# A change to a kernel

A Trainium2 kernel in raw Bass. Each change is traced through the code before it is run; then its result is given, and at the end why.

## The inputs

From the reference program:

~~~python
kernel_name = 'mk_decoder_postln_d1_seqx_r4_7e9924'
~~~

The reference program's inputs, by name, type and shape:

~~~text
x: float32 [4, 1024, 256]
ctx_1024: float32 [4, 77, 256]
L0_attn_w_q: float32 [256, 256]
L0_attn_w_k: float32 [256, 256]
L0_attn_w_v: float32 [256, 256]
L0_attn_w_o: float32 [256, 256]
L0_xattn_Wq: float32 [256, 256]
L0_xattn_bq: float32 [256]
L0_xattn_Wk: float32 [256, 256]
L0_xattn_bk: float32 [256]
L0_xattn_Wv: float32 [256, 256]
L0_xattn_bv: float32 [256]
L0_ffn_gate_w: float32 [256, 8]
L0_ffn_gate_b: float32 [8]
L0_ffn_w1: float32 [8, 256, 1024]
L0_ffn_b1: float32 [8, 1024]
L0_ffn_w2: float32 [8, 1024, 256]
L0_ffn_b2: float32 [8, 256]
~~~

## The kernel

This version passes the check below. Parts that the changes do not touch are left out, as marked.

~~~python
from contextlib import ExitStack
import numpy as np
import concourse.bass as bass
from concourse import mybir
F32, BF16 = mybir.dt.float32, mybir.dt.bfloat16
I32, U32 = mybir.dt.int32, mybir.dt.uint32
ALU, ACT, AX = mybir.AluOpType, mybir.ActivationFunctionType, mybir.AxisListType
P = 128
B, S, D = 4, 1024, 256
C = 77
CP = 96
H, HD = 16, 16
NE, F = 8, 1024
KD = D // P
TB = S // P
NT = B * TB
FT = F // P
NH = B * H
EPS = 1e-5
BETA = D ** -0.5
STACK = 6 * HD
FULL = STACK + 3
ROWS_E = B * S + P
# ... lines 24 to 28 left out
PER = H // KD
# ... lines 30 to 32 left out
class Ticks:
    def __init__(self, sem, per=0, by=1, credit=0):
        self.sem, self.per, self.by, self.credit = sem, per, by, credit
    def value(self, it, k):
        return it * (self.per * self.by) + (k + self.credit) * self.by
    def wait(self, eng, it, k):
# ... lines 39 to 41 left out
        eng.wait_ge(self.sem, v)
def settle(eng, sem):
    eng.sem_inc(sem, 1)
def build_program(nc, x, xT, wqT, wkT, wvT, woT, ctxT, cWqT, cbq, cWk, cbk, cWv, cbv,
                  gate_w, gate_b, w1, b1T, w2, b2, eye, lower, steps, out):
    g = Shared()
    g.x, g.xT, g.wqT, g.wkT, g.wvT, g.woT = x, xT, wqT, wkT, wvT, woT
# ... lines 49 to 53 left out
    with ExitStack() as st:
        def sb(n, s, d=F32): return st.enter_context(nc.sbuf_tensor(n, s, d))
        def sem(n, **kw): return Ticks(st.enter_context(nc.semaphore(n)), **kw)
        g.ident = sb("ident", [P, P])
        g.below = sb("below", [P, P])
        g.ones = sb("ones", [P, P])
        g.step_c = sb("step_c", [P, steps.shape[1]])
        g.run = sb("run", [P, NE])
# ... lines 62 to 78 left out
        at = 0
        for name, n in (("iota8", NE), ("region", NE), ("tiles", FFN_TILES), ("token", NT),
                        ("pads", NE + SPARE), ("anew", NE * (TB + 1))):
            g.col[name] = slice(at, at + n)
            at += n
        stream(nc, g)
def stream(nc, g):
# ... lines 86 to 92 left out
    RING = 4
    HALF = S // 2
    SCALE = float(HD) ** -0.5
    VW = 32
    GROUPS = 8
# ... lines 98 to 111 left out
    GATE = slice(D, D + NE)
    RANK = [slice(D + NE + i * TB * NE, D + NE + (i + 1) * TB * NE) for i in range(2)]
    Q_ROWS, K_ROWS = "lmh", "hml"
# ... lines 115 to 131 left out
    def feeds(p):
        turn, s = divmod(p, TURN)
        return (0, 3).index(s) if turn == TURNS - 1 and s in (0, 3) else None
    def in_pa(n):
        return n >= 2 * (PAIRS - LEAD) + 2
    def group(b, i):
        c, m = (i // 4, i // 2 % 2) if b else (i // 2 % 2, i // 4)
        return c, m, i % 2
    def nth(b, i):
        return (b - 1) * TB + i + 1
    with ExitStack() as st:
        def sb(n, s, d=F32): return st.enter_context(nc.sbuf_tensor(n, s, d))
        def ps(n, s, d=F32): return st.enter_context(nc.psum_tensor(n, s, d))
        def sem(n): return st.enter_context(nc.semaphore(n))
        q_dram = nc.dram_tensor("q_parts", [NH, 3 * HD, S], BF16).ap()
        k_dram = nc.dram_tensor("k_parts", [NH, 3 * HD, S], BF16).ap()
        o_dram = nc.dram_tensor("attention_out", [NH, P, QC], F32).ap()
        m_dram = nc.dram_tensor("minus_maxima", [NH, 32, P], BF16).ap()
        r_dram = nc.dram_tensor("reciprocals", [NH // PER, P, S // HD], F32).ap()
        def room(at, n):
            return g.arena[:, at:at + n]
        qs = [room(1024 * i, 512).bitcast(BF16)[0:FULL, :] for i in range(RING)]
        ks = [room(1024 * i + 512, 512).bitcast(BF16)[0:FULL, :] for i in range(RING)]
        ex_room = room(4096, 4096)
        ex = ex_room.rearrange("p (n s) -> p n s", n=4)
        v_all = room(8192, 4096).rearrange("p (h t d) -> p h t d", h=2 * H, t=TB)
        part = room(12288, 1536).bitcast(BF16).rearrange("p (w a c) -> p w a c", w=2, a=3)
# ... lines 159 to 162 left out
        w_qk = spaces[0][:, :].rearrange("p (w k d) -> p w k d", w=2, k=KD)
# ... lines 164 to 176 left out
        o_sums = [sb(f"o_sums{i}", [P, S // HD]) for i in range(2)]
# ... lines 178 to 181 left out
        x0 = g.flat[:, 0:KD * S].rearrange("p (k s) -> p k s", k=KD)
        late = [ex_room[:, 768 * i:768 * (i + 1)] for i in range(5)] + [o_rep[:, 0:768]]
        first_part = [part[:, i] for i in range(2)] + [ap.bitcast(BF16).rearrange("p (a c) -> p a c", a=3) for ap in late]
        spare_rows = g.flat[:, KD * S:KD * S + SPARE * PAYLOAD].rearrange("p (e w) -> p e w", w=PAYLOAD)
        pad_rows = [g.flat[:, KD * S + at:KD * S + at + PAYLOAD] for at in range(0, NE * (D - 4), D - 4)]
# ... lines 187 to 217 left out
        full = cum
        b2_sb = sb("b2_sb", [P, NE, D])
        xg = [sb(f"xg{i}", [P, PAYLOAD]) for i in range(XS)]
        y_tag = [sb(f"y_tag{i}", [P, 2], I32) for i in range(TAGS)]
        early_room, late_room = xg[2][:, :], x1[:, :, :].rearrange("p i d -> p (i d)")
        xgT = [sb(f"xgT{i}", [P, KD, P]) for i in range(2)]
        w1_e = g.flat[:, 0:KD * F].rearrange("p (k f) -> p k f", k=KD)
        hT = [spaces[i][:, :].rearrange("p (f t) -> p f t", f=FT) for i in range(2)]
        y = [spaces[2][:, i * D:(i + 1) * D] for i in range(2)]
        xr = g.x2_tiles
        c_stats = spaces[2][:, 512:704].rearrange("p (j s) -> p j s", j=NT)
        c_mv = spaces[2][:, 704:768].rearrange("p (j s) -> p j s", j=NT)
        c_dev, c_rstd = (spaces[2][:, 768 + i * NT:768 + (i + 1) * NT] for i in range(2))
        pa = [ps(f"pa{i}", [P, S]) for i in range(2)]
        pb = [ps(f"pb{i}", [P, HALF]) for i in range(2)]
        po = ps("po", [P, HALF])
        px = ps("px", [P, HALF])
        banks = [px, po, pb[0], pb[1]]
        def score_bank(n, half):
            return pa[n % 2][:, half * HALF:(half + 1) * HALF] if in_pa(n) else pb[half][:, :]
        def ex_of(n):
            return spaces[n % 4 * 2][:, :] if n >= MOVED and n % 4 < 2 else ex[:, n % 4]
        def proj_bank(j):
            return (pb[0] if j == MAIN_PROJ else px)[:, 0:D]
# ... lines 242 to 248 stand in the diff
        loaded = [sem(f"loaded{i}") for i in range(RING)]
        neg_stored = [sem(f"neg_stored{i}") for i in range(2)]
        rows_in = [sem(f"rows_in{i}") for i in range(RING)]
        o_stored = [sem(f"o_stored{i}") for i in range(2)]
        o_back, sums_back = ([sem(f"{n}{i}") for i in range(2)] for n in ("o_back", "sums_back"))
        recs_stored, reps_in = sem("recs_stored"), sem("reps_in")
        x1_in = [sem(f"x1_in{i}") for i in range(XR)]
        x2_out = [sem(f"x2_out{i}") for i in range(B)]
        dump_out, spare_in, pads_in = sem("dump_out"), sem("spare_in"), sem("pads_in")
        first_rows, second_rows = ([sem(f"{n}{i}") for i in range(B)] for n in ("first_rows", "second_rows"))
        first_made, first_h, first_rest, first_m, first_l, first_v = (
            sem(f"first_{n}") for n in ("made", "h", "rest", "m", "l", "v"))
        qk_made, v_made, h_done, v_done, rest_done, m_done, l_done = (
            sem(n) for n in ("qk_made", "v_made", "h_done", "v_done", "rest_done", "m_done", "l_done"))
        weights_mm, weights_made = sem("weights_mm"), sem("weights_made")
        a_done, max_done, b_done, e_done, pv_done = (sem(n) for n in ("a_done", "max_done", "b_done", "e_done", "pv_done"))
        v_ready, neg_split, neg_t, o_out = sem("v_ready"), sem("neg_split"), sem("neg_t"), sem("o_out")
        rec_made, scaled = sem("rec_made"), sem("scaled")
        projected, turned_1, scored, p_turned, crossed, turned_2, gated, ranked = (
            sem(n) for n in ("projected", "turned_1", "scored", "p_turned", "crossed", "turned_2", "gated", "ranked"))
        b_copied, soft_done, p_copied, c_copied, gap_exped = (
            sem(n) for n in ("b_copied", "soft_done", "p_copied", "c_copied", "gap_exped"))
        added, stat_1_done, aggr_1_done, norm_1_done = sem("added"), sem("stat_1"), sem("aggr_1"), sem("norm_1")
        cmax_done, crec_done, mixed, stat_2_done, aggr_2_done, norm_2_done = (
            sem(n) for n in ("cmax", "crec", "mixed", "stat_2", "aggr_2", "norm_2"))
        logits_done, top_done, index_done = sem("logits"), sem("top"), sem("index")
        var_1_done, rstd_1_done, var_2_done, rstd_2_done, reweighted = (
            sem(n) for n in ("var_1", "rstd_1", "var_2", "rstd_2", "reweighted"))
        route = sem("route")
        ROUTE = ["top_f", "hot_0", "hot_1", "both", "gap", "count_0", "count", "rank", "base", "run", "pos", "region",
                 "pick_0", "sum_0", "pick_1", "sum_1", "pos_i", "one_plus", "w_first", "w_second", "token", "weight"]
        set_up, spare_set, pads_set, pads_at = sem("set_up"), sem("spare_set"), sem("pads_set"), sem("pads_at")
        table_1, table_2 = sem("table_1"), sem("table_2")
        TABLE = ["full_i", "shift", "tiles", "cum", "past", "expert", "weighted", "before", "row", "rows_128", "row_at",
                 "expert_at", "left_1", "left_2", "early"]
        TABLE_2 = ["full_i", "shift", "tiles", "late", "cum", "step", "step_last", "step_tiles", "past", "expert", "weighted",
                   "before", "row", "row_0", "rows_128", "row_at", "expert_at"]
        turned_x, half_done, up_done, down_done = (sem(n) for n in ("turned_x", "half_done", "up_done", "down_done"))
        x_taken, relu_done = sem("x_taken"), sem("relu_done")
        w1_copied, kept, raw_done, result_done = sem("w1_copied"), sem("kept"), sem("raw"), sem("result")
        xg_in = [sem(f"xg_in{i}") for i in range(XS)]
        y_out = [sem(f"y_out{i}") for i in range(TAGS)]
        b2_in = sem("b2_in")
        settled_pool, settled_act = sem("settled_pool"), sem("settled_act")
        sums_in = [sem(f"sums_in{n}") for n in range(NG)]
        c_stat, c_aggr, c_var, c_rstd_done, c_normed, out_stored = (
# ... lines 295 to 300 stand in the diff
            top_row = X_ROWS - P if which == 0 else NE - 1
            return eng.value_load(g.table[0:1, which, tile:tile + 1], min_val=0, max_val=top_row)
        def wide(ap, tile_last, n):
            return (ap.rearrange("p (o e) -> p o e", o=1) if tile_last else ap.rearrange("p (t o) -> p t o", o=1)
                    ).to_broadcast([P, n, NE])
        def rows_of(dram, n):
            return dram[n * GT * P:(n + 1) * GT * P, :].rearrange("(p t) d -> p t d", t=GT)
        SET_UP = RING + 7
        def routed(b, name):
            return b * len(ROUTE) + ROUTE.index(name) + 1
        def read_by(p):
            s = p % TURN
            j, before = tile_of(p)
            b = next_batch(p)
            if weights_step(p) is not None:
                return weights_made, weights_step(p) + 1
            if feeds(p) is not None:
                return x_taken, feeds(p) + 1
            if s == 0 and b:
                return rest_done, nth(b, p // TURN % TB)
            if s == 1 and before is not None:
                return c_copied, before + 1
            if s == 2 and j is not None:
                if ranks_step(p) is not None:
                    return route, routed(ranks_step(p), "rank")
                return (logits_done, before + 1) if before is not None else (added, j + 1)
            if s == 3 and b:
                return v_done, nth(b, p // TURN % TB)
            if s >= 4 and j is not None:
                return ((b_copied, j + 1), (soft_done, j + 1), (p_copied, j + 1), (mixed, j + 1))[s - 4]
            return None
        with nc.Block() as block:
# ... lines 333 to 353 stand in the diff
                        sp.wait_ge(b_done, 2 * TB * (i - RING + 1))
                        settle(sp, g.settled_dma)
                    if i % PER == 0:
                        for which in range(2):
                            if b == 0:
# ... lines 359 to 370 stand in the diff
                                 neg_turned[i % 2][:, :]).then_inc(neg_stored[i % 2], 16)
                def load_rows(i):
                    sp.wait_ge(neg_stored[i % 2], 16 * (i // 2 + 1))
                    sp.dma_start(qs[i % RING][STACK:FULL, :], m_dram[i, 0:3 * TB].rearrange("(a t) p -> a (t p)", a=3)
                                 ).then_inc(rows_in[i % RING], 16)
                def store_out(i):
                    sp.wait_ge(o_out, i + 1)
                    sp.dma_start(o_dram[i], o_sb[i % 2][:, :]).then_inc(o_stored[i % 2], 16)
                def load_out(i):
                    n, h = divmod(i, PER)
                    b, k = divmod(n, KD)
                    sp.wait_ge(o_stored[i % 2], 16 * (i // 2 + 1))
                    if i == 0:
                        sp.wait_ge(first_made, GROUPS + TB)
                    if i == H:
                        sp.wait_ge(spare_in, 16)
                    if h == 0 and n >= 2:
                        sp.wait_ge(scaled, n - 1)
                    if h == 0 and b >= 2:
                        sp.wait_ge(projected, TB * (b - 1))
                    settle(sp, g.settled_dma)
                    by_dim = o_dram[i].rearrange("(j c) q -> c j q", j=4)
                    sp.dma_start(g.attn_t[HD * h:HD * (h + 1), b % 2, k, :].rearrange("c (j q) -> c j q", j=4), by_dim[0:HD]
                                 ).then_inc(o_back[n % 2], 16)
                    sp.dma_start(o_sums[n % 2][HD * h:HD * (h + 1), :], by_dim[HD].rearrange("j (x q) -> j x q", x=4)
# ... lines 396 to 399 left out
                def load_reps(n):
# ... lines 401 to 404 left out
                    by_head = r_dram[n].rearrange("(h c) q -> h (c q)", h=PER).rearrange("h (o s) -> h o s", o=1)
                    sp.dma_start(o_rep[:, :], by_head.to_broadcast([PER, HD, S])).then_inc(reps_in, 16)
                def load_x(n):
                    b, c = n // 2 + 1, n % 2
                    if n:
                        sp.wait_ge(v_made, 4 * n)
                        settle(sp, g.settled_dma)
                    for k in range(KD):
                        sp.dma_start(xs[:, k, :], g.xT[k * P:(k + 1) * P, b * S + c * HALF:b * S + (c + 1) * HALF]
                                     ).then_inc(x_next, 16)
                def load_x1(j):
                    if j >= XR:
                        sp.wait_ge(mixed, j - XR + 1)
                        settle(sp, g.settled_dma)
                    sp.dma_start(x1[:, j % XR, :], g.x[j * P:(j + 1) * P, :]).then_inc(x1_in[j % XR], 16)
                def store_x2(j):
                    b, t = divmod(j, TB)
                    sp.wait_ge(norm_2_done, j + 1)
                    sp.dma_start(g.x2_dram[j * P:(j + 1) * P, :], pay[b % 2][:, t, 0:D]).then_inc(x2_out[b], 16)
                def load_w1(n):
                    if n == 0:
                        sp.wait_ge(weights_made, WEIGHTS)
                        settle(sp, g.settled_dma)
                    sp.dma_start(g.w1_sb[:, n // KD, n % KD, :], g.w1[n // KD, n % KD * P:(n % KD + 1) * P, :]
                                 ).then_inc(g.w1_in.sem, 16)
                def load_xg(tile):
                    row = number(sp, tile, 0)
                    if tile >= XS:
                        sp.wait_ge(kept, tile - XS + 1)
# ... lines 434 to 452 stand in the diff
                load_rows(0)
                for i in range(NH):
                    turn, late_half = divmod(i, 2)
                    n, s = divmod(i, PER)
                    if i + 3 < NH:
                        load(i + 3)
                    if late_half and turn % 4 == 3 and (c := turn // 4 + 1) < 2 * (B - 1):
                        load_x(c)
                    if i + 1 < NH:
                        store_neg(i + 1)
                    if n and s == 1:
                        spread_recs(n - 1)
                    if i == NH - 1:
                        sp.wait_ge(v_ready, NH)
                        settle(sp, g.settled_dma)
                        load_w2(sp, 5)
                        sp.wait_ge(b_done, 2 * TB * (NH - 2))
                        settle(sp, g.settled_dma)
                        load_w2(sp, 0)
                        sp.wait_ge(pv_done, MOVED // 2 - 1)
                        settle(sp, g.settled_dma)
                        load_w2(sp, 2)
                    if i:
                        store_out(i - 1)
                    if i + 1 < NH:
                        load_rows(i + 1)
                    if n and s == 1:
                        if n == 1:
                            for m in range(KD):
                                for which in range(2):
                                    sp.wait_ge(first_out[m][which], 96)
# ... lines 484 to 486 left out
                    b = i // H + 1
                    if late_half and b < B:
                        store_group(b, turn % TB)
# ... lines 490 to 494 left out
                    if i == 4:
                        sp.wait_ge(spare_set, 2)
                        rows = NE * ROWS_E
                        sp.dma_start(g.xe_dram[rows:rows + SPARE * P, :].rearrange("(k p) d -> p k d", p=P), spare_rows
# ... lines 499 to 504 left out
                    if H <= i < H + g.w1_loads:
                        load_w1(i - H)
                    if i == H + g.w1_loads:
# ... lines 508 to 519 left out
                    if i == 3 * H + 3:
                        for which in range(2):
                            sp.wait_ge(parts_out[which], 48 * 4 * (B - 1))
                        sp.wait_ge(v_ready, 3 * H)
# ... lines 524 to 532 left out
                spread_recs(NH // PER - 1)
                load_reps(NH // PER - 1)
                for tile in range(FFN_TILES):
                    j = NT - TB + tile - SHIFT
                    if 0 < tile < FFN_TILES - XS:
                        if tile + XS == EARLY:
                            sp.wait_ge(table_2, len(TABLE_2))
                            for b in range(2, B):
                                sp.wait_ge(second_rows[b], 16 * TB)
                            sp.wait_ge(pads_in, 16 * NE)
                        load_xg(tile + XS)
                    if MAIN_PROJ < j < NT - 1:
                        load_x1(j + 1)
                    if MAIN_PROJ < j <= NT:
                        store_x2(j - 1)
                    if tile == TB + SHIFT + 3:
                        sp.wait_ge(pads_set, 1)
                        sp.wait_ge(pads_at, 1)
                        for e in range(NE):
                            row = sp.value_load(pad_i[0:1, e:e + 1], min_val=0, max_val=X_ROWS - P)
                            sp.dma_start(g.xe_dram[bass.ds(row, P), :], pad_rows[e]).then_inc(pads_in, 16)
                for i in range(TAGS):
                    sp.wait_ge(y_out[i], 16 * len(range(i, FFN_TILES, TAGS)))
                for n in range(NG):
                    settle(sp, g.settled_dma)
                    sp.dma_start(xr[:, n * GT:(n + 1) * GT, :], rows_of(g.x2_dram, n)).then_inc(sums_in[n], 16)
            @block.gpsimd
            def _(pool):
# ... lines 561 to 566 stand in the diff
                pool.dma_start(c_bk[:, :], g.cbk).then_inc(cross_in, 16)
                pool.dma_start(c_bq[:, :], g.cbq).then_inc(cross_in, 16)
                pool.dma_start(c_bv[:, :], g.cbv.rearrange("(a n) -> a n", a=1)).then_inc(cross_in, 16)
                pool.wait_ge(set_up, SET_UP)
                def values(i):
                    b = i // H
                    if i >= 2:
                        pool.wait_ge(pv_done, HP * (i - 1))
                    if i == 0:
                        pool.wait_ge(first_v, TB)
                    elif i % H == 0:
                        pool.wait_ge(v_done, TB * b)
                    pool.tensor_tensor(vs[i % 2][:, :, 0:HD], v_all[:, i % (2 * H)], one.rearrange("p (t d) -> p t d", t=TB),
                                       ALU.mult).then_inc(v_ready, 1)
                def split(i):
                    pool.wait_ge(max_done, TB * (i + 1))
                    if i >= 2:
                        pool.wait_ge(neg_t, i - 1)
                    parts = [neg_parts[i % 2][:, TB * a:TB * (a + 1)] for a in range(3)]
                    src = neg[i % 2][:, :]
                    pool.tensor_tensor(parts[0], src, one[:, 0:TB], ALU.mult).then_inc(neg_split, 1)
                    pool.wait_ge(neg_split, 4 * i + 1)
                    pool.tensor_tensor(left[:, :], src, parts[0], ALU.subtract).then_inc(neg_split, 1)
                    pool.wait_ge(neg_split, 4 * i + 2)
                    pool.tensor_tensor(parts[1], left[:, :], one[:, 0:TB], ALU.mult).then_inc(neg_split, 1)
                    pool.wait_ge(neg_split, 4 * i + 3)
                    pool.tensor_tensor(parts[2], left[:, :], parts[1], ALU.subtract).then_inc(neg_split, 1)
                def lower_parts(b, i):
                    which = i % 2
                    n = nth(b, i)
                    pool.wait_ge(rest_done, n)
                    pool.tensor_copy(part[:, which, 1, :], rest[:, n % 2, :]).then_inc(m_done, 1)
                    pool.wait_ge(m_done, n)
                    pool.tensor_tensor(part[:, which, 2, :], rest[:, n % 2, :], part[:, which, 1, :], ALU.subtract
                                       ).then_inc(l_done, 1)
                def scale_heads(n):
                    b, k = divmod(n, KD)
                    pool.wait_ge(o_back[n % 2], 16 * PER * (n // 2 + 1))
# ... lines 605 to 644 left out
                for p in range(PAIRS):
# ... lines 646 to 658 left out
                    n, r = divmod(p, HP * PER)
# ... lines 660 to 663 left out
                    if done >= 0 and s in (2, 3, 5, 6):
                        t = 2 * (2, 3, 5, 6).index(s)
# ... lines 666 to 686 left out
                for tile in range(FFN_TILES):
                    j = NT - TB + tile - SHIFT
                    since = tile - SHIFT
                    if tile == 1:
                        scale_heads(NH // PER - 1)
# ... lines 692 to 714 left out
                for n in range(NG):
                    own = slice(n * GT, (n + 1) * GT)
# ... lines 717 to 721 left out
            def _(pe):
                def whole(out, lhsT, rhs, start, stop):
                    return pe.matmul(out, lhsT, rhs, start=start, stop=stop)
                def quarters(out, lhsT, rhs, start, stop):
                    m = lhsT.shape[1]
                    for at in range(0, m, 32):
                        end = min(at + 32, m)
                        mm = pe.matmul(out[at:end], lhsT[:, at:end], rhs, start=start, stop=stop, tile_position=(0, at))
                    return mm
                def project_qk(product, out, x, cols, m, which):
                    for k in range(KD):
                        mm = product(out[:, :], w_qk[:, which, k, m * P:(m + 1) * P], x[:, k, cols], k == 0, k == KD - 1)
                    return mm
                def project_v(product, out, x, at):
                    for k in range(KD):
                        mm = product(out[:, 0:D], x[:, k, at:at + P], w_v[:, k, :], k == 0, k == KD - 1)
                    return mm
                def cross_weights(i):
# ... lines 740 to 751 left out
                    else:
                        b = i - 2 * KD - 1
                        for k in range(KD):
                            whole(px[0:C, 0:D], c_x[:, k, b * C:(b + 1) * C], c_w[:, 2, k, :], k == 0, False)
                        mm = whole(px[0:C, 0:D], g.ones[0:1, 0:C], c_bv[:, :], False, True)
                    mm.then_inc(weights_mm, 1)
                def proj(j):
# ... lines 759 to 762 left out
                    product = quarters if j <= MAIN_PROJ else whole
# ... lines 764 to 771 left out
                def score(j):
                    pe.wait_ge(b_copied, j + 1)
                    cols = slice(j // TB * C, j // TB * C + C)
                    out = px[:, 0:C]
                    product = quarters if j < MAIN_PROJ else whole
                    for k in range(KD):
                        product(out, turned_b[:, k, :], fold[:, k, cols], k == 0, False)
                    product(out, g.ones[:, :], fold_b[:, cols], False, True).then_inc(scored, 1)
# ... lines 780 to 782 left out
                def cross(j):
                    pe.wait_ge(p_copied, j + 1)
                    product = quarters if j < MAIN_PROJ else whole
# ... lines 786 to 793 left out
                def gate(j):
                    pe.wait_ge(c_copied, j + 1)
                    product = quarters if j < MAIN_GATE else whole
# ... lines 797 to 799 left out
                def ranks(b):
                    pe.wait_ge(route, routed(b, "both"))
                    flat = both[:, :, :].rearrange("p t e -> p (t e)")
                    product = quarters if b < B - 2 else whole
                    product(px[:, RANK[0]], g.below[:, :], flat, True, True)
                    product(px[:, RANK[1]], g.ones[:, :], flat, True, True).then_inc(ranked, 1)
# ... lines 806 to 814 left out
                def side(p):
# ... lines 816 to 827 left out
                    elif s == 0:
                        c, m, which = group(b, turn % TB)
                        pe.wait_ge(x_next, 32 * (2 * (b - 1) + c + 1))
                        project_qk(quarters, px, xs, slice(0, HALF), m, which).then_inc(qk_made, 1)
# ... lines 832 to 849 left out
                def score_max(n):
                    i, t = divmod(n, TB)
                    if t == 0:
                        pe.wait_ge(loaded[i % RING], 96 * (i // RING + 1))
                    if n >= 2:
                        pe.wait_ge(max_done, n - 1)
                    for half in range(2):
                        mm = quarters(pa[n % 2][:, half * HALF:(half + 1) * HALF],
                                      qs[i % RING][0:STACK, t * P:(t + 1) * P],
                                      ks[i % RING][0:STACK, half * HALF:(half + 1) * HALF], True, True)
                    mm.then_inc(a_done, 1)
                def score_exp(n, half):
                    i, t = divmod(n, TB)
                    if t == 0 and half == 0:
                        pe.wait_ge(rows_in[i % RING], 16 * (i // RING + 1))
                    if in_pa(n):
                        pe.wait_ge(max_done, NH * TB - 1 + n % 2)
                        pe.wait_ge(e_done, 2 * n - 3 + half)
                    elif n:
                        pe.wait_ge(e_done, 2 * n - 1 + half)
                    quarters(score_bank(n, half), ks[i % RING][:, t * P:(t + 1) * P],
                             qs[i % RING][:, half * HALF:(half + 1) * HALF], True, True).then_inc(b_done, 1)
                def sums(n):
                    i, t = divmod(n, TB)
                    if t == 0:
                        pe.wait_ge(v_ready, i + 1)
                        if i:
                            pe.wait_ge(o_out, i)
                    pe.wait_ge(e_done, 2 * n + 2)
                    for j in range(4):
                        mm = pe.matmul(po[32 * j:32 * j + VW, 0:QC], vs[i % 2][:, t, :],
                                       ex_of(n)[:, j * QC:(j + 1) * QC], start=t == 0, stop=t == TB - 1,
# ... lines 882 to 891 stand in the diff
                        pe.wait_ge(first_rest, i - 3)
                    project_qk(whole, banks[i % 4], x0, slice(c * HALF, (c + 1) * HALF), m, which).then_inc(first_made, 1)
                pe.wait_ge(v_in, 16)
                for t in range(TB):
                    if t < 4:
                        pe.wait_ge(first_rest, t + 5)
                    else:
                        pe.wait_ge(first_v, t - 3)
                    project_v(whole, banks[t % 4], x0, t * P).then_inc(first_made, 1)
                pe.wait_ge(set_up, SET_UP)
                for n in range(2 * LEAD):
                    score_max(n)
                pe.wait_ge(first_v, TB)
                for p in range(PAIRS):
                    score_exp(2 * p, 0)
                    if p:
                        sums(2 * p - 2)
                    score_exp(2 * p, 1)
                    if p:
                        sums(2 * p - 1)
                    score_exp(2 * p + 1, 0)
                    if p + LEAD < PAIRS:
                        score_max(2 * (p + LEAD))
                    score_exp(2 * p + 1, 1)
                    side(p)
# ... lines 917 to 993 left out
            def _(act):
                def first_high(i):
                    act.wait_ge(first_made, i + 1)
                    act.copy(first_part[i][:, 0, :], banks[i % 4][:, :]).then_inc(first_h, 1)
                def first_middle(i):
                    act.wait_ge(first_rest, i + 1)
                    act.copy(first_part[i][:, 1, :], rest[:, i % 2, :]).then_inc(first_m, 1)
                def take_v(out, b, t, signal):
                    act.copy(v_all[:, b % 2 * H:(b % 2 + 1) * H, t, :], out[:, 0:D].rearrange("p (h d) -> p h d", h=H)
                             ).then_inc(signal, 1)
                def exponentials(n):
                    for half in range(2):
# ... lines 1006 to 1008 left out
                        if n == MOVED and half == 0:
                            act.wait_ge(scaled, NH // PER - 1)
                        act.activation(ex_of(n)[:, half * HALF:(half + 1) * HALF], score_bank(n, half), ACT.Exp,
# ... lines 1012 to 1017 left out
                def high_part(b, i):
                    which = i % 2
                    n = nth(b, i)
                    act.wait_ge(qk_made, n)
                    if n > 2:
                        act.wait_ge(parts_out[which], 48 * ((n - 1) // 2))
                    else:
                        act.wait_ge(first_out[0][which], 96)
                    act.copy(part[:, which, 0, :], px[:, :]).then_inc(h_done, 1)
# ... lines 1027 to 1056 left out
                def behind(p):
                    turn, s = divmod(p, TURN)
                    j, before = tile_of(p)
                    b = next_batch(p)
                    n = weights_step(p)
                    if n is not None:
                        if n < KD:
                            act.wait_ge(weights_mm, n + 1)
                            act.activation(c_k[:, n, :], px[:, 0:B * C], ACT.Identity, bias=c_bk[:, n:n + 1]
                                           ).then_inc(weights_made, 1)
                    elif feeds(p) is not None:
                        copy_x(feeds(p))
                    elif s == 0 and b:
                        high_part(b, turn % TB)
                    elif s == 1 and before is not None:
                        copy_2(before)
                    elif s == 3 and b:
                        i = turn % TB
                        act.wait_ge(v_made, nth(b, i))
                        if i == 0 and b >= 2:
                            act.wait_ge(v_ready, H * (b - 1))
                        take_v(px, b, i, v_done)
                    elif s == 4 and j is not None:
                        copy_1(j)
                    elif s == 6 and j is not None:
                        copy_p(j)
                    if s == 5 and j is not None:
                        soft(j)
# ... lines 1085 to 1095 stand in the diff
                for m in range(KD):
                    for which in range(2):
                        act.wait_ge(first_out[m][which], 96)
                for p in range(PAIRS):
                    exponentials(2 * p)
                    if p and p % HP == 0:
                        take_output(p // HP - 1)
                    exponentials(2 * p + 1)
                    behind(p)
                act.wait_ge(b_done, 2 * NH * TB)
                settle(act, settled_act)
                load_w2(act, 1, halves[1])
                take_output(NH - 1)
                settle(act, settled_act)
                load_w2(act, 3)
                def relu(tile):
                    e = number(act, tile, 1)
                    act.wait_ge(up_done, tile + 1)
                    if tile >= 2:
                        act.wait_ge(down_done, tile - 1)
                    for f in range(FT):
                        ins = act.activation(hT[tile % 2][:, f, :], pH[tile % 2][:, f, :], ACT.Relu,
                                             bias=g.b1_sb[:, bass.ds(e * FT + f, 1)])
                    ins.then_inc(relu_done, 1)
                act.wait_ge(table_1, len(TABLE))
# ... lines 1121 to 1149 left out
            def _(dve):
                def first_remainder(i):
                    dve.wait_ge(first_h, i + 1)
                    if i >= 2:
                        dve.wait_ge(first_l, i - 1)
                    dve.tensor_tensor(rest[:, i % 2, :], banks[i % 4][:, :], first_part[i][:, 0, :], ALU.subtract
                                      ).then_inc(first_rest, 1)
                def first_low(i):
                    dve.wait_ge(first_m, i + 1)
                    dve.tensor_tensor(first_part[i][:, 2, :], rest[:, i % 2, :], first_part[i][:, 1, :], ALU.subtract
                                      ).then_inc(first_l, 1)
                def remainder(b, i):
                    which = i % 2
                    n = nth(b, i)
                    dve.wait_ge(h_done, n)
                    if n > 2:
                        dve.wait_ge(l_done, n - 2)
                    dve.tensor_tensor(rest[:, n % 2, :], px[:, :], part[:, which, 0, :], ALU.subtract).then_inc(rest_done, 1)
# ... lines 1168 to 1187 left out
                def reciprocals(n):
                    dve.wait_ge(sums_back[n % 2], 16 * PER * (n // 2 + 1))
# ... lines 1190 to 1286 left out
                def rows(b):
# ... lines 1288 to 1311 left out
                def tabled_1(name):
                    return TABLE.index(name) + 1
                def tabled_2(name):
                    return TABLE_2.index(name) + 1
                def early_tiles(stage):
# ... lines 1317 to 1320 left out
                    if stage == 0:
# ... lines 1322 to 1329 left out
                        dve.tensor_tensor_scan(cum[:, :], g.ones[:, 0:NE], tiles[:, :], 0.0, ALU.mult, ALU.add).then_inc(table_1, 1)
# ... lines 1331 to 1354 left out
                def late_tiles(stage):
# ... lines 1356 to 1359 left out
                    if stage == 0:
# ... lines 1361 to 1370 left out
                        dve.tensor_tensor_scan(cum[:, :], g.ones[:, 0:NE], tiles[:, :], 0.0, ALU.mult, ALU.add).then_inc(table_2, 1)
# ... lines 1372 to 1402 left out
                def side_taken(p):
# ... lines 1404 to 1438 left out
                    if s == 6:
# ... lines 1440 to 1443 left out
                        if done >= 0 and since == 1:
                            rows(done)
# ... lines 1446 to 1448 left out
                    if turn == TURNS - 3 and s in (1, 4, 5, 6):
                        early_tiles((1, 4, 5, 6).index(s))
                def copy_w1(tile, k, e):
                    if tile:
                        dve.wait_ge((half_done, up_done)[k], tile)
                    dve.tensor_copy(w1_e[:, k], g.w1_sb[:, bass.ds(e, 1), k].rearrange("p e f -> p (e f)")).then_inc(w1_copied, 1)
                dve.memset(g.ones[:, :], 1.0).then_inc(set_up, 1)
                for i in range(2):
                    dve.memset(vs[i][:, :, HD:VW], 1.0).then_inc(set_up, 1)
                    dve.memset(neg_parts[i][:, :], 0.0).then_inc(set_up, 1)
                for i in range(RING):
                    dve.memset(ks[i][STACK:FULL, :], 1.0).then_inc(set_up, 1)
                dve.memset(g.run[:, :], 0.0)
                dve.memset(pr[:, C:CP], 0.0)
                dve.memset(fold_b[:, :], 0.0)
                dve.memset(cv[64:CP, :, :], 0.0).then_inc(g.settled, 1)
                dve.memset(g.neg_half[:, :], -0.5).then_inc(set_up, 1)
                dve.memset(eps[:, :], EPS).then_inc(set_up, 1)
                for i in range(GROUPS):
                    first_remainder(i)
                    if i:
                        first_low(i - 1)
                first_low(GROUPS - 1)
                for i in range(2):
                    dve.memset(pay[i][:, :, D:PAYLOAD], 0.0)
# ... lines 1474 to 1480 stand in the diff
                        maxima(2 * (p + LEAD))
                    if p == PAIRS - 1:
                        g.w1_in.wait(dve, 0, g.w1_loads)
                        e = number(dve, 0, 1)
                        dve.wait_ge(projected, MAIN_PROJ + 1)
                        for k in range(KD):
                            copy_w1(0, k, e)
                    side_taken(p)
                    if p + LEAD < PAIRS:
                        maxima(2 * (p + LEAD) + 1)
                    i, s = divmod(p, HP)
                    if s == 0 and i + 1 < NH:
                        turn_neg(i + 1)
                    n, s = divmod(p, HP * PER)
                    if n and s == HP + 1:
                        reciprocals(n - 1)
                    if p == 8:
                        dve.wait_ge(const_in, 16 * CONSTANTS)
                        dve.wait_ge(spare_set, 1)
                        dve.tensor_copy(spare_rows[:, :, D].bitcast(I32), g.step_c[:, g.col["pads"]][:, NE:NE + SPARE]
                                        ).then_inc(spare_set, 1)
                def keep(tile):
                    dve.wait_ge(xg_in[tile % XS], 16 * (tile // XS + 1))
                    if tile >= TAGS:
                        dve.wait_ge(y_out[tile % TAGS], 16 * (tile // TAGS))
# ... lines 1506 to 1526 left out
                reciprocals(NH // PER - 1)
                dve.wait_ge(b2_in, 16)
                for tile in range(FFN_TILES):
# ... lines 1530 to 1557 left out
                    if tile == 1:
                        dve.wait_ge(scaled, NH // PER)
                        result(0)
                    if tile == SHIFT + 1:
                        positions(B - 2)
                        rows(B - 2)
# ... lines 1564 to 1577 left out
                    if tile == TB + SHIFT + 1:
                        counts(B - 1)
                        positions(B - 1)
                        rows(B - 1)
# ... lines 1582 to 1603 left out
def kernel(**inputs):
# ... lines 1605 to 1617 left out
    arrays = {
        "x": lay(a["x"].reshape(B * S, D)),
        "xT": lay(a["x"].reshape(B * S, D).T),
        "wqT": lay(a["L0_attn_w_q"].T), "wkT": lay(a["L0_attn_w_k"].T),
# ... lines 1622 to 1630 left out
        "eye": np.eye(P, dtype=f32), "lower": np.triu(np.ones((P, P), f32), 1), "steps": steps,
# ... lines 1632 to 1639 left out
~~~

## The check

Each version is built for the chip and then run in the instruction-level simulator with its race detector on. The run must end, and the outputs must be finite and agree with the reference within bounds. A version can fail by a data race, a semaphore race, a deadlock, NaN or inf, wrong values, a read of memory that it has not written, or a refusal by the build. The simulator fills memory that was never written with NaN and refuses most reads of bytes that still belong to an earlier tile. The race detector takes semaphore waits and drains, with what follows from them, as order. Queue order serves between TensorE's matmuls and transposes, except in the row-tile case below; on another engine it does not order a compute instruction's write after an earlier compute instruction's read, whatever the distance. It also counts as data races, when nothing orders them, two engines on one PSUM bank and 32-partition quadrant, reads included; two matmuls from different row tiles of one tiling mode into one bank and quadrant; and two Pool instructions in which different Q7 cores both read or both write the same 16 partitions, the cores being counted from each operand's start partition. A wait on an engine's compute instruction covers its earlier compute instructions. Most reads of SBUF or PSUM bytes last written under another tensor's name are refused, padding included.

## Change 1, to the kernel above

~~~diff
--- before.py
+++ after.py
@@ -242,7 +242,7 @@
         pH = [pa[i][:, :].rearrange("p (f t) -> p f t", f=FT) for i in range(2)]
         pX = [bank[:, 0:D].rearrange("p (k t) -> p k t", k=KD) for bank in (px, px, po)]
         pY = [pb[i][:, 0:D] for i in range(2)]
-        w_in, v_in, x_in, x_next = sem("w_in"), sem("v_in"), [sem(f"x_in{c}") for c in range(2)], sem("x_next")
+        w_in, v_in, x_in, x_next = [sem(f"w_in_{n}") for n in "qk"], sem("v_in"), [sem(f"x_in{c}") for c in range(2)], sem("x_next")
         const_in, cross_in = sem("const_in"), sem("cross_in")
         first_out = [[sem(f"first_out_{n}{m}") for n in "qk"] for m in range(KD)]
         parts_out = [sem(f"parts_out_{n}") for n in "qk"]
@@ -295,6 +295,31 @@
             sem(n) for n in ("c_stat", "c_aggr", "c_var", "c_rstd", "c_normed", "out_stored"))
         def load_w2(eng, e, f=slice(0, FT)):
             eng.dma_start(g.w2_sb[:, e, f], g.w2[e].rearrange("(f p) d -> p f d", p=P)[:, f]).then_inc(g.w2_in.sem, 16)
+        def store_parts(eng, b, i, source, landed):
+            c, m, which = group(b, i)
+            dram, rows = ((q_dram, Q_ROWS), (k_dram, K_ROWS))[which]
+            head = b * H + m * PER
+            for r, name in enumerate(rows):
+                eng.dma_start(dram[head:head + PER, HD * r:HD * (r + 1), c * HALF:(c + 1) * HALF],
+                              source[:, "hml".index(name), :]).then_inc(landed, 16)
+        def store_first(eng, i):
+            c, m, which = group(0, i)
+            eng.wait_ge(first_l, i + 1)
+            store_parts(eng, 0, i, first_part[i], first_out[m][which])
+        def load_parts(eng, i, which):
+            at = 0
+            for n in (3, 2, 1):
+                rows = slice(at, at + HD * n)
+                if which == 0:
+                    eng.dma_start(qs[i % RING][rows, :], q_dram[i, HD * (3 - n):3 * HD]).then_inc(loaded[i % RING], 16)
+                else:
+                    eng.dma_start(ks[i % RING][rows, :], k_dram[i, 0:HD * n]).then_inc(loaded[i % RING], 16)
+                at += HD * n
+        def load_first_x(eng, c, k):
+            eng.dma_start(x0[:, k, c * HALF:(c + 1) * HALF], g.xT[k * P:(k + 1) * P, c * HALF:(c + 1) * HALF]
+                          ).then_inc(x_in[c], 16)
+        def load_w_qk(eng, which):
+            eng.dma_start(w_qk[:, which], (g.wqT, g.wkT)[which].rearrange("(k p) n -> p k n", p=P)).then_inc(w_in[which], 16)
         W2_LOADS = NE + 1
         halves = [slice(i * FT // 2, (i + 1) * FT // 2) for i in range(2)]
         def number(eng, tile, which):
@@ -333,21 +358,12 @@
             @block.sync
             def _(sp):
                 def store_group(b, i):
-                    c, m, which = group(b, i)
-                    dram, rows = ((q_dram, Q_ROWS), (k_dram, K_ROWS))[which]
-                    if b == 0:
-                        sp.wait_ge(first_l, i + 1)
-                        source, landed = first_part[i], first_out[m][which]
-                    else:
-                        n = nth(b, i)
-                        sp.wait_ge(l_done, n)
-                        if n > 2:
-                            sp.wait_ge(parts_out[which], 48 * ((n - 1) // 2))
-                        source, landed = part[:, which], parts_out[which]
-                    head = b * H + m * PER
-                    for r, name in enumerate(rows):
-                        sp.dma_start(dram[head:head + PER, HD * r:HD * (r + 1), c * HALF:(c + 1) * HALF],
-                                     source[:, "hml".index(name), :]).then_inc(landed, 16)
+                    n = nth(b, i)
+                    which = i % 2
+                    sp.wait_ge(l_done, n)
+                    if n > 2:
+                        sp.wait_ge(parts_out[which], 48 * ((n - 1) // 2))
+                    store_parts(sp, b, i, part[:, which], parts_out[which])
                 def load(i):
                     b, m = divmod(i // PER, KD)
                     if i >= RING:
@@ -359,12 +375,8 @@
                                 sp.wait_ge(first_out[m][which], 96)
                             else:
                                 sp.wait_ge(parts_out[which], 48 * (4 * (b - 1) + 3 + m))
-                    at = 0
-                    for n in (3, 2, 1):
-                        rows = slice(at, at + HD * n)
-                        sp.dma_start(qs[i % RING][rows, :], q_dram[i, HD * (3 - n):3 * HD]).then_inc(loaded[i % RING], 16)
-                        sp.dma_start(ks[i % RING][rows, :], k_dram[i, 0:HD * n]).then_inc(loaded[i % RING], 16)
-                        at += HD * n
+                    for which in range(2):
+                        load_parts(sp, i, which)
                 def store_neg(i):
                     sp.wait_ge(neg_t, i + 1)
                     sp.dma_start(m_dram[i].rearrange("c (q r) -> q c r", q=4),
@@ -434,19 +446,17 @@
                         sp.wait_ge(turned_x, tile - XS + 1)
                         settle(sp, g.settled_dma)
                     sp.dma_start(xg[tile % XS][:, :], g.xe_dram[bass.ds(row, P), :]).then_inc(xg_in[tile % XS], 16)
-                for which, w in enumerate((g.wqT, g.wkT)):
-                    sp.dma_start(w_qk[:, which], w.rearrange("(k p) n -> p k n", p=P)).then_inc(w_in, 16)
+                load_w_qk(sp, 0)
                 for c in range(2):
-                    for k in range(KD):
-                        sp.dma_start(x0[:, k, c * HALF:(c + 1) * HALF], g.xT[k * P:(k + 1) * P, c * HALF:(c + 1) * HALF]
-                                     ).then_inc(x_in[c], 16)
+                    load_first_x(sp, c, 0)
                 sp.dma_start(w_v[:, :, :], g.wvT.rearrange("(k p) n -> p k n", p=P)).then_inc(v_in, 16)
-                for i in range(4):
-                    store_group(0, i)
-                load(0)
-                load(1)
-                for i in range(4, GROUPS):
-                    store_group(0, i)
+                for i in range(0, 4, 2):
+                    store_first(sp, i)
+                sp.wait_ge(first_out[0][0], 96)
+                for i in range(2):
+                    load_parts(sp, i, 0)
+                for i in range(4, GROUPS, 2):
+                    store_first(sp, i)
                 load(2)
                 load_x(0)
                 store_neg(0)
@@ -561,6 +571,8 @@
                 one = g.ones[:, :]
                 for c in range(2):
                     pool.wait_ge(x_in[c], 16 * KD)
+                for i in range(1, GROUPS, 2):
+                    store_first(pool, i)
                 pool.dma_start(c_x[:, :, :], g.ctxT.rearrange("(k p) n -> p k n", p=P)).then_inc(cross_in, 16)
                 for i, w in enumerate((g.cWk, g.cWqT, g.cWv)):
                     pool.dma_start(c_w[:, i], w.rearrange("(k p) n -> p k n", p=P)).then_inc(cross_in, 16)
@@ -882,10 +894,14 @@
                                        tile_position=(0, 32 * j))
                     if n % 2:
                         mm.then_inc(pv_done, 1)
-                pe.wait_ge(w_in, 32)
+                pe.wait_ge(set_up, 1)
+                for _ in range(26):
+                    whole(banks[1][:, 0:P], g.ones[:, :], g.ones[:, :], True, True)
                 pe.wait_ge(x_in[0], 16 * KD)
                 for i in range(GROUPS):
                     c, m, which = group(0, i)
+                    if i < 2:
+                        pe.wait_ge(w_in[which], 16)
                     if i == 2:
                         pe.wait_ge(x_in[1], 16 * KD)
                     if i >= 4:
@@ -1085,11 +1101,17 @@
                     done, since = divmod(turn - DELAY, TB)
                     if s == 7 and since == 0 and done >= 1:
                         gap_exp(done - 1)
+                load_first_x(act, 0, 1)
+                load_w_qk(act, 1)
+                load_first_x(act, 1, 1)
                 for i in range(GROUPS):
                     first_high(i)
                     if i:
                         first_middle(i - 1)
                 first_middle(GROUPS - 1)
+                act.wait_ge(first_out[0][1], 96)
+                for i in range(2):
+                    load_parts(act, i, 1)
                 for t in range(TB):
                     act.wait_ge(first_made, GROUPS + t + 1)
                     take_v(banks[t % 4], 0, t, first_v)
@@ -1474,7 +1496,7 @@
                 dve.memset(spare_rows, 0.0).then_inc(spare_set, 1)
                 for n in range(2 * LEAD):
                     maxima(n)
-                    if n == TB + 2:
+                    if n == TB:
                         turn_neg(0)
                 for p in range(PAIRS):
                     if p + LEAD < PAIRS:
~~~

### Trace

1. The diff, hunk by hunk.
 - `w_in` becomes a list of two semaphores, one for q and one for k.
 - New helpers: `store_parts`, `store_first`, `load_parts`, `load_first_x`, `load_w_qk`. They touch `q_dram`, `k_dram`, `qs`, `ks`, `x0`, `w_qk`, `first_out`, `loaded`, `x_in`, `w_in`.
 - `store_group` keeps only the later batches, on SP.
 - `load(i)` calls `load_parts(sp, i, which)` for both values of `which`.
 - SP opening: half of the x and w loads, even groups stored, q parts of heads 0 and 1 loaded, then `load(2)`.
 - Pool stores groups 1, 3, 5, 7.
 - PE: 26 warm-up matmuls into `banks[1]`, and waits on `w_in[which]`.
 - Act: three loads before its copies; later the k parts of heads 0 and 1.
 - DVE: `turn_neg(0)` after `maxima(TB)` rather than `maxima(TB + 2)`.

2. Does each `w_in` wait see its own load? SP raises `w_in[0]` by 16 and Act raises `w_in[1]` by 16. PE waits on `w_in[0]` at i = 0 and `w_in[1]` at i = 1. Groups 2 to 7 follow both waits on the same queue. `if i < 2: pe.wait_ge(w_in[which], 16)` closes it.

3. Are all four quarters of `x0` loaded? SP loads (c, k) = (0, 0) and (1, 0); Act loads (0, 1) and (1, 1). Each `x_in[c]` ends at 32 = 16 * KD, and PE waits for all 32 before using half c. Two queues share the semaphore, but only the full total is waited for, so no partial fill can satisfy it. The targets are disjoint.

4. Warm-up matmuls. `banks = [px, po, pb[0], pb[1]]`, so the output is `po[:, 0:128]`, one bank, fp32. The operand `g.ones` is written by DVE's memset, the first printed increment of `set_up`. The printed increments are 1 + 4 + 4 + 2 = 11 = RING + 7, all from DVE, so a value of 1 means that `ones` is written. Group 1 later writes `po` with start at k == 0, also through `whole`. Both run on TensorE in the same tile shape, and the Trainium skill's TensorE page says that matmuls complete in program order. No reader of `po` sits between them.

5. Store counts. `group(0, i)` gives c = i // 2 % 2, m = i // 4, which = i % 2. Groups 0 and 2 are q, m = 0, halves 0 and 1; groups 1 and 3 are k, m = 0. Each group issues three DMAs worth 48 in all. Thus `first_out[0][0]` reaches 96 from SP's stores and `first_out[0][1]` reaches 96 from Pool's. Groups 4 to 7 fill `first_out[1][*]` likewise. Both sides of each DMA are BF16, so no cast is asked of SP.

6. Heads 0 and 1. SP waits `first_out[0][0] >= 96` and then reads `q_dram[0]` and `q_dram[1]`. Act executes `act.wait_ge(first_out[0][1], 96)` and then reads `k_dram[0]` and `k_dram[1]`. `loaded[0]` and `loaded[1]` each gain 48 from each queue, and PE waits for 96. These reads are ordered.

7. Head 2. After `store_first(sp, 4)` and `store_first(sp, 6)`, SP calls `load(2)`. With i = 2, `i >= RING` is false, and `i % PER` with PER = 8 is 2, so neither wait in `load` runs. `load_parts(sp, 2, 1)` then reads `k_dram[2, 0:48]`, `k_dram[2, 0:32]` and `k_dram[2, 0:16]`. Who writes these bytes? `store_parts` for groups 1 and 3 has head = 0 and writes `dram[0:8, ...]`, head 2 included. Pool issues those DMAs, with completion on `first_out[0][1]`.

8. Does SP hold any order after `first_out[0][1]` reached 96? Its printed waits before `load(2)` are `first_l >= 1`, `first_l >= 3`, `first_out[0][0] >= 96`, `first_l >= 5` and `first_l >= 7`. Does `first_l >= 7` carry it? That increment is DVE's `first_low(6)`, after `first_m >= 7` from Act's `first_middle(6)`. Act's wait on `first_out[0][1]` stands after `first_middle(GROUPS - 1)`, later than anything `first_l` 7 follows. DVE waits only on `first_h`, `first_m` and `first_l` there. PE waits on `first_rest`, weights and x. None follows the landing of Pool's stores. `first_out[0][0]` tracks q stores only.

9. Was this covered before? The removed `load(0)` had i % PER == 0 and made SP wait for both `first_out[0][0]` and `first_out[0][1]`, after which `load(2)` inherited the order. The replacement keeps only `sp.wait_ge(first_out[0][0], 96)`. The k wait went to Act, and SP takes nothing back from Act before `load(2)`. The Trainium skill's DMA page says that nothing but the completion semaphore orders a DMA reading what an earlier one wrote. The store and the load of `k_dram[2]` are therefore unordered.

10. Head 3. `load(3)` follows `store_neg(0)` and `load_rows(0)`. `store_neg(0)` waits for `neg_t`, which follows the maxima of head 0, hence PE's `loaded[0] >= 96`, hence Act's k load after its `first_out[0][1]` wait. Head 3 is ordered; only head 2 comes too early. Heads 8 onward wait inside `load`.

11. Could a hang come first? Pool's stores need `first_l` up to 8, which needs only Act's and DVE's opening loops and PE's groups. Act's new wait needs Pool's groups 1 and 3, whose `first_l` is 2 and 4, both produced before Act reaches it. `take_v` then proceeds, `first_v` reaches 8 and `values(0)` runs. No cycle appears.

12. `turn_neg(0)` at n == TB: `split(0)` needs `max_done >= 8`, and DVE has issued nine maxima by then. Inside Pool's `values(0)` the only wait is for `first_v`. `maxima(8)` belongs to head 1 and, by n // TB, to the other `neg` buffer. The body of `turn_neg` is left out, but nothing printed turns against the move.

13. Weighing: one fault stands, SP's read of `k_dram[2]` in `load(2)` with no order after Pool's stores of groups 1 and 3. The missing order holds on every schedule, so the race detector should report it. Stale or unwritten data would be only a timing-dependent form of the same fault. The forecast is a data race on DRAM.

Verdict before the run: it fails with a data race (chance of passing: 5 in 100).

### Result

The version failed with a data race.

~~~text
RaceCondition: Single-core race (core 0)
READ(k_parts) without proper synchronization with prior op WRITE(k_parts) that updates first_out_k0 to 16, but this READ only waited on first_out_k0 >= 0. Both are SDMA packets (numbered per (queue, engine) ring, over the whole run, in the order their producers registered them): prior is packets on SWDGE queue 0 (qPoolDynamic) engines 0,1,2,3,4,5,6,7 (#0 on engine 0); current is packets on HWDGE queue of SP (qSPDynamicHW) engines 0,1,2,3,4,5,6,7,8,9,10,11,12,13,14,15 (#25 on engine 0): different DMA queues, and nothing but a waited semaphore orders packets across queues. Remedy: wait the earli [cut]
Prior Instruction I-2985 :  PL DMACopy wait:S[first_l]>=2 out=[dt.bfloat16@k_parts_set:[[49152, 8], [1024, 16], [1, 512]]] in=[dt.bfloat16@w2_sb_set+26112:[[32768, 128], [1, 1], [1, 512]]] queue=qPoolDynamic mode=Copy oob_is_err=True cce_op=AluOpType.bypass single_packet=False ant_dge_precooked=False  update:S[first_out_k0]+=16
Current Instruction I-82 :  SP DMACopy out=[dt.bfloat16@w2_sb_set+5120:[[32768, 48], [1, 1024]]] in=[dt.bfloat16@k_parts_set+98304:[[1024, 48], [1, 1024]]] queue=qSPDynamicHW mode=Copy oob_is_err=True cce_op=AluOpType.bypass single_packet=False ant_dge_precooked=True  update:S[loaded2]+=16
~~~

## Trying a fix

Step 7, completed by step 8, already found it: I-2985 is Pool's store of group 1 on `first_out_k0`, and I-82 is SP's `load(2)`, reading at 98304 = 2 * 48 * 1024, head 2, without that wait. The remedy text is cut. SP needs both k stores landed.

~~~diff
--- before.py
+++ after.py
@@ -458,4 +458,5 @@
                 for i in range(4, GROUPS, 2):
                     store_first(sp, i)
+                sp.wait_ge(first_out[0][1], 96)
                 load(2)
                 load_x(0)
~~~

The count 96 is the full total of groups 1 and 3, so every k load of heads 2 to 7 on SP follows both stores. Pool needs only `x_in` and `first_l`, neither of which follows this wait, so no cycle appears. Head 8 waits inside `load`. A second fault may still show: `load_x(0)` no longer follows `first_l` 8, and the room of `xs` is left out, but it is likely its own. Chance of passing: 87 in 100.

The patched version passed the check.

The run confirms that the added wait cures the race in the simulator; the patched version was not run on a chip. The wait orders a little more than the race needs: the q loads of `load(2)` need only `first_out[0][0]` but now stand behind the k stores too. Waiting just before `load_parts(sp, 2, 1)` would spare them (not run). The forecast's doubt about `xs` was a guess at left-out lines, and no such fault showed.

## Why change 1 failed

The Trainium skill's DMA page gives the completion semaphore as the order for a DMA that reads what an earlier one wrote, and the deciding rule, as the message puts it, is that nothing but a waited semaphore orders packets across queues. Before the change, the wait for both semaphores in SP's `load(0)` protected `load(2)`, which came later on SP. A chip could read stale `k_parts` bytes (not run).

The trace in hindsight. The trace's forecast was right. Step 8 decided it by listing SP's waits before `load(2)` and following `first_l >= 7` back without meeting the landing of Pool's stores; step 9 named the lost wait. Step 10 rests partly on left-out lines, since the body of `turn_neg` and the increment of `neg_t` are not printed. Step 12 leaves the move of `turn_neg(0)` open for the same reason. The pass of the patched version settles, for the simulator only and for all of them together, the warm-up matmuls, the split `w_in`, the shared `x_in` and the moved `turn_neg(0)`. It does not test step 10's chain for head 3, because the added wait stands earlier on SP and orders `load(3)` by itself.

To carry over. When DMA stores and the first loads that read them are split over several queues, check every later load that had relied on a removed wait of its own queue, here `load(2)`, and find, for each buffer that it reads, the completion wait that it still follows, whether its own issuing engine makes that wait or a chain of waits carries it over from another engine.
